# A change to a kernel

A Trainium2 kernel in raw Bass. Each change is traced through the code before it is run; then its result is given, and at the end why.

## The inputs

From the reference program:

~~~python
kernel_name = 'mk_adj_preln_d4_adj_128_38d3dd'
~~~

The reference program's inputs, by name, type and shape:

~~~text
x: float32 [64, 256, 128]
adj: float32 [256, 256]
L0_gnn_b_lin: float32 [256]
L0_gnn_a: float32 [256]
L1_gnn_Wi: float32 [128, 128]
L1_gnn_bi: float32 [128]
L1_gnn_We: float32 [256, 1]
L1_gnn_be: float32 [1]
L1_gnn_Wn: float32 [256, 128]
L1_gnn_bn: float32 [128]
L1_gnn_Wm: float32 [256, 128]
L1_gnn_bm: float32 [128]
L2_gnn_q: float32 [128, 128]
L2_gnn_k: float32 [128, 128]
L2_gnn_v: float32 [128, 128]
L3_gnn_w3_w: float32 [128, 256]
L3_gnn_w3_b: float32 [128]
L3_gnn_u3_w: float32 [128, 128]
L3_gnn_u3_b: float32 [128]
L3_gnn_w4_w: float32 [128, 256]
L3_gnn_w4_b: float32 [128]
L3_gnn_w5_w: float32 [128, 256]
L3_gnn_w5_b: float32 [128]
L3_gnn_u5_w: float32 [128, 128]
L3_gnn_u5_b: float32 [128]
~~~

## The kernel

This version passes the check below. Parts that the changes do not touch are left out, as marked.

~~~python
from contextlib import ExitStack
import concourse.bass as bass
from concourse import mybir
F32 = mybir.dt.float32
ALU = mybir.AluOpType
ACT = mybir.ActivationFunctionType
AXIS = mybir.AxisListType
P = 128
N = 256
NB = N // P
E = 256
EC = E // P
NEG_SLOPE0 = 0.2
# ... lines 14 to 17 left out
GROUPS = 4
ROWS = P // GROUPS
LOTS_B = EC * ROWS
LOTS = 2 * LOTS_B
BLOCKS = GROUPS * NB
RING = 8
ROUNDS = LOTS // RING
LEAD = 3
POST = dict(score=5, exp=6, transpose=10, copy=11, aggregate=12, tanh=14, residual=15)
PRE = dict(stats=40, norm=43, transpose=46, copy=49, project=57, evacuate=61)
# ... lines 28 to 31 left out
LN3 = dict(stats=2, norm=5, transpose=9, copy=10)
L3_AT, L3_PERIOD = 12, 22
L3 = dict(message=0, copy=2, gates=4, reset=7, update=9, candidate=10, z_gate=12, tanh=13, state=15, transpose=18, back=20)
# ... lines 35 to 45 stand in the diff
    for half in (0, LOTS_B):
        put(vector, POST, half, score=7, transpose=1.5, residual=3.4)
# ... lines 48 to 56 stand in the diff
    put(scalar, L2, 0, copy=9.6, tanh=9.6, exp=9.5)
# ... lines 58 to 74 stand in the diff
        for at in (POST["score"], POST["transpose"], PRE["stats"]):
            spare[half + at] += 1
    for at in (LN1["stats"], LN2["stats"], LN3["stats"], L1["elu"], L1["recv_elu"], L2["residual"]):
        spare[at] += 1
    for s in range(STEPS):
# ... lines 80 to 85 stand in the diff
    PAIRS = BATCHES // 2
    x_rows = x.rearrange("b (r p) d -> b p r d", p=P)
    out_rows = out.rearrange("b (r p) d -> b p r d", p=P)
# ... lines 89 to 96 left out
        def at(self, per_turn, more):
            if self.it is None:
                return per_turn * self.m + more
            return self.it * per_turn + (2 * per_turn + more)
    def need(eng, sem, value):
        if isinstance(value, int) and value <= 0:
            return
        eng.wait_ge(sem, value)
# ... lines 105 to 111 left out
    with ExitStack() as ctx:
        def sb(name, shape):
            return ctx.enter_context(nc.sbuf_tensor(name, shape, F32))
        def bank(name):
            return ctx.enter_context(nc.psum_tensor(name, [P, 512], F32))
        def sem(name):
            return ctx.enter_context(nc.semaphore(name))
        ident = sb("ident", [P, P])
# ... lines 120 to 123 left out
        A = sb("A", [P, NB, N])
        AT = sb("AT", [P, NB, N])
        a_col = sb("a_col", [P, EC])
        a_lin = sb("a_lin", [P, EC])
# ... lines 128 to 135 stand in the diff
        Wi = sb("Wi", [P, P])
        We = sb("We", [P, 2])
        be = sb("be", [P, 1])
        We_tgt_wide = sb("We_tgt_wide", [P, P])
        Wn = sb("Wn", [P, 2, P])
        Wm = sb("Wm", [P, 2, P])
        bm_half = sb("bm_half", [1, P])
        cols = sb("cols", [P, 7])
        bias3 = sb("bias3", [P, 3])
        raw2 = sb("raw2", [P, 2, P])
        Wv = sb("Wv", [P, P])
# ... lines 147 to 151 left out
        qT, kT, u3T, u5T_half = (turned[:, n, :] for n in range(4))
        X0 = sb("X0", [P, 2, NB, P])
# ... lines 154 to 160 stand in the diff
        mv0 = sb("mv0", [P, NB, 2])
        var0 = sb("var0", [P, NB])
# ... lines 163 to 187 left out
        h1T = sb("h1T", [P, 2 * N])
        exp1 = sb("exp1", [P, 2 * N])
        xhT = sb("xhT", [P, 2 * N])
        xh = sb("xh", [P, 4, P])
        src_bias = sb("src_bias", [P, 4])
        edge = sb("edge", [P, 2, NB, N])
        aggT = sb("aggT", [P, 2 * N])
        selfT = sb("selfT", [P, 2 * N])
        exp1r = sb("exp1r", [P, 2 * N])
        recvT = sb("recvT", [P, 2 * N])
        h2T = sb("h2T", [P, 2 * N])
        YT = sb("YT", [P, 2 * N])
        HV = sb("HV", [P, 4, P + 1])
# ... lines 201 to 208 left out
        rh = sb("rh", [P, 2 * N])
        cand = sb("cand", [P, 2 * N])
# ... lines 211 to 217 stand in the diff
        gp_const, dve_const, pe_const = sem("gp_const"), sem("dve_const"), sem("pe_const")
# ... lines 219 to 228 stand in the diff
        ln_stats = [sem(f"ln{n}_stats") for n in (1, 2, 3)]
        ln_mv = [sem(f"ln{n}_mv") for n in (1, 2, 3)]
        ln_eps = [sem(f"ln{n}_eps") for n in (1, 2, 3)]
        ln_rstd = [sem(f"ln{n}_rstd") for n in (1, 2, 3)]
        ln_shift = [sem(f"ln{n}_shift") for n in (1, 2, 3)]
        h_ready = [sem(f"h{n}_ready") for n in (1, 2, 3)]
        hT_psum = [sem(f"h{n}T_psum") for n in (1, 2, 3)]
        hT_ready = [sem(f"h{n}T_ready") for n in (1, 2, 3)]
        xh_psum, xh_exp, xh_min, xhT_ready = (sem(n) for n in "xh_psum xh_exp xh_min xhT_ready".split())
        edge_psum, src_ready, xh_ready, edge_tanh, edge_ready = (sem(n) for n in "edge_psum src_ready xh_ready edge_tanh edge_ready".split())
        agg1_psum, aggT_ready, selfT_ready = (sem(n) for n in "agg1_psum aggT_ready selfT_ready".split())
        recv_psum, recv_exp, recv_min, recvT_ready = (sem(n) for n in "recv_psum recv_exp recv_min recvT_ready".split())
        out1_psum, x2_ready = sem("out1_psum"), sem("x2_ready")
        y_psum, yT_ready, hv_ready, logit_psum, tanh2_ready = (sem(n) for n in "y_psum yT_ready hv_ready logit_psum tanh2_ready".split())
        exp2_ready, weight2_ready, agg2_psum, inv2_ready, x3_ready = (sem(n) for n in "exp2_ready weight2_ready agg2_psum inv2_ready x3_ready".split())
        x3_held = sem("x3_held")
        m_psum, mT_ready, r_psum, tr_ready, rh_ready, z_psum, tz_ready = (sem(n) for n in "m_psum mT_ready r_psum tr_ready rh_ready z_psum tz_ready".split())
        cand_psum, cand_ready, diff_ready, gated_ready = (sem(n) for n in "cand_psum cand_ready diff_ready gated_ready".split())
        state_ready, state_psum, state_back = (sem(n) for n in "state_ready state_psum state_back".split())
        out_ready, out_stored = sem("out_ready"), sem("out_stored")
# ... lines 249 to 258 left out
        def _(sp):
            def load(dst, src, done=loaded_rest):
                sp.dma_start(dst, src, allow_slow_non_contiguous=True).then_inc(done, 16)
            sp.sem_inc(out_stored, 16)
# ... lines 263 to 303 left out
        def _(gp):
            gp.memset(ident[:], 0.0).then_inc(gp_const, 1)
# ... lines 306 to 311 stand in the diff
                gp.tensor_tensor(minus_mean_, mean, minus_one[:, 0:width], ALU.mult)
                gp.tensor_tensor(eps_var, var_, eps[:, 0:width], ALU.add).then_inc(sem_eps, 1)
                gp.wait_ge(sem_eps, value)
                gp.tensor_tensor(rstd_, eps_var, minus_half[:, 0:width], ALU.pow).then_inc(sem_rstd, 1)
                gp.wait_ge(sem_rstd, value)
                gp.tensor_tensor(shift_, minus_mean_, rstd_, ALU.mult).then_inc(sem_shift, 1)
            def pre(value):
                norm_factors(mv0[:, :, 0], mv0[:, :, 1], var0[:], rstd0[:], minus_mean0[:], shift0[:], NB,
                             pre_mv, pre_eps, pre_rstd, pre_shift, value)
# ... lines 321 to 330 stand in the diff
                        if t == ln["stats"] and runs:
                            norm(n, turn)
            run_turns(gp, body)
        @block.vector
        def _(dve):
            def constant(ins, step, done=dve_const):
                ins.then_inc(done, 1)
                dve.wait_ge(done, step)
            def setup_layer0():
                constant(dve.memset(a_window[:], 0.0), 2)
                dve.wait_ge(loaded, 16 * LOADS0)
                dve.tensor_scalar(a_window[:, :, ROWS - 1:ROWS], a_col[:].unsqueeze(2), 1.0 - NEG_SLOPE0, None, ALU.mult)
# ... lines 343 to 353 stand in the diff
                    dve.memset(ones[:], 1.0)
                    dve.memset(HV[:, :, P:P + 1], 1.0)
                    dve.tensor_copy(We_tgt_wide[:], We[:, 1:2].to_broadcast([P, P]))
# ... lines 357 to 363 left out
                if t == SETUP_REST["vector_turned"]:
                    dve.wait_ge(pe_rest_const, 1)
                    dve.tensor_copy(turned[:, 0:3], R1[:, 0:3 * P].rearrange("p (n k) -> p n k", n=3))
                    dve.tensor_scalar(turned[:, 3], R1[:, 3 * P:4 * P], 0.5, None, ALU.mult)
                    constant(dve.tensor_copy(W345[:], R0[:, 0:3 * P].rearrange("p (n k) -> p n k", n=3)), 5, dve_rest_const)
                    constant(dve.tensor_tensor(W345[:, 0], W345[:, 0], W345[:, 1], ALU.subtract), DVE_REST_TURNED, dve_rest_const)
# ... lines 370 to 422 stand in the diff
                                                        lin_i[:, y, r:r + 1], ALU.subtract, ALU.add)
                    last.then_inc(exp_bias_ready, 1)
# ... lines 425 to 431 stand in the diff
                    dve.wait_ge(tanh0_ready, value)
                    dve.scalar_tensor_tensor(X1[:, NB * y:NB * y + NB], tanh0[:], 0.5, X0[:, y], ALU.mult,
                                             ALU.add).then_inc(x1_ready, 1)
            def stats(t, ln, n, src, pair):
                if t == ln["stats"]:
# ... lines 437 to 443 stand in the diff
                        last = dve.bn_aggr(mv[:, n, r], st[:, n, r])
                    last.then_inc(ln_mv[n], 1)
# ... lines 446 to 452 stand in the diff
                pair = turn.at(1, 0)
                if t == LN1["stats"]:
# ... lines 455 to 461 stand in the diff
                if t == L1["mask"]:
                    dve.wait_ge(edge_tanh, pair)
                    for y in range(2):
                        last = dve.scalar_tensor_tensor(edge[:, y], edge[:, y], 1.0, maskT[:], ALU.add, ALU.mult)
                    last.then_inc(edge_ready, 1)
                if t == L1["agg_copy"]:
# ... lines 468 to 474 stand in the diff
                                      ALU.add).then_inc(x2_ready, 1)
            def layer2(t, turn):
# ... lines 477 to 480 left out
                if t == L2["mask"]:
                    dve.wait_ge(exp2_ready, pair)
                    dve.tensor_tensor(weight2[:], weight2[:], AT[:].unsqueeze(1).to_broadcast([P, 2, NB, N]),
# ... lines 484 to 497 stand in the diff
            def layer3(t, turn):
                pair = turn.at(1, -1)
                if t == LN3["stats"]:
# ... lines 501 to 505 left out
                for cols_, blocks_, _, gates, step, _ in layer3_parts(turn, s):
                    if p == L3["update"]:
                        dve.wait_ge(tr_ready, step)
                        dve.scalar_tensor_tensor(rh[:, cols_], tr[:, cols_], 1.0, h3T[:, cols_], ALU.add, ALU.mult).then_inc(rh_ready, 1)
# ... lines 510 to 521 stand in the diff
                    if p == L3["back"] and s == STEPS - 1:
                        dve.wait_ge(state_psum, step)
                        dve.wait_ge(out_stored, turn.at(32, -48))
                        dve.tensor_tensor(OUT[:, blocks_], rows(gates[:, cols_]), X3_held[:, blocks_], ALU.add).then_inc(out_ready, 1)
# ... lines 526 to 550 left out
        def _(act):
            def blocks(turn, t):
                y, p = divmod(t, LOTS_B)
                row, c = divmod(p, EC)
                place, rnd = t % RING, t // RING
# ... lines 556 to 566 stand in the diff
                    act.wait_ge(pre_shift, value)
                    for r in range(NB):
                        last = act.activation(H0[:, y, r], X0[:, y, r], ACT.Relu, bias=shift0[:, r:r + 1], scale=rstd0[:, r:r + 1])
                    last.then_inc(h0_ready, 1)
                if p == PRE["copy"]:
# ... lines 572 to 582 stand in the diff
                    for r in range(NB):
                        last = act.activation(prob[:, r], S[y][:, r * N:(r + 1) * N], ACT.Exp, bias=exp_bias[:, r:r + 1],
                                              accum_out=row_sum[:, r:r + 1])
                    last.then_inc(prob_ready, 1)
                if p == POST["copy"]:
                    act.wait_ge(probT_psum, value)
                    act.activation(probT[:], PB[:].rearrange("p (r i) -> p r i", r=NB), ACT.Copy).then_inc(probT_ready, 1)
                if p == POST["tanh"]:
                    act.wait_ge(attn_psum, value)
                    act.wait_ge(half_inv_ready, value)
# ... lines 593 to 601 left out
            def layer1(t, turn):
                pair = turn.at(1, 0)
                norm(t, LN1, 0, X1, h1, pair)
                if t == LN1["copy"]:
                    act.wait_ge(hT_psum[0], pair)
# ... lines 607 to 616 stand in the diff
                        for r in range(NB):
                            n = NB * y + r
                            last = act.activation(edge[:, y, r], S[1][:, y * N:(y + 1) * N], ACT.Tanh,
                                                  bias=src_bias[:, n:n + 1], scale=0.5)
# ... lines 621 to 643 stand in the diff
                if t == L2["exp"]:
                    act.wait_ge(tanh2_ready, pair)
                    act.activation(weight2[:], logit2[:], ACT.Exp, scale=LOGIT_BOUND2).then_inc(exp2_ready, 1)
            def layer3(t, turn):
                pair = turn.at(1, -1)
                norm(t, LN3, 2, X3_held, h3, pair)
                if t == LN3["copy"]:
                    act.wait_ge(hT_psum[2], pair)
                    act.activation(h3T[:], R0[:], ACT.Copy).then_inc(hT_ready[2], 1)
# ... lines 653 to 655 left out
                for cols_, blocks_, messages, gates, step, _ in layer3_parts(turn, s):
                    if p == L3["copy"]:
                        act.wait_ge(m_psum, step)
                        act.activation(mT[:, cols_], messages[:, cols_], ACT.Copy).then_inc(mT_ready, 1)
                    if p == L3["reset"]:
                        act.wait_ge(r_psum, step)
                        act.activation(tr[:, cols_], gates[:, cols_], ACT.Tanh, bias=bias3[:, 1:2], scale=0.5).then_inc(tr_ready, 1)
                    if p == L3["z_gate"]:
                        act.wait_ge(z_psum, step)
                        act.activation(tz[:, cols_], gates[:, cols_], ACT.Tanh, bias=bias3[:, 0:1], scale=0.5).then_inc(tz_ready, 1)
                    if p == L3["tanh"]:
                        act.wait_ge(cand_psum, step)
                        act.activation(cand[:, cols_], messages[:, cols_], ACT.Tanh, bias=bias3[:, 2:3]).then_inc(cand_ready, 1)
                    if p == L3["back"] and s < STEPS - 1:
                        act.wait_ge(state_psum, step)
                        act.activation(h3[:, blocks_], rows(gates[:, cols_]), ACT.Copy).then_inc(state_back, 1)
# ... lines 672 to 692 left out
        def _(pe):
            def mm(dst, lhsT, rhs, start=True, stop=True):
                return pe.matmul(dst, lhsT, rhs, start=start, stop=stop)
            def setup_layer0():
                pe.wait_ge(gp_const, 2)
                pe.wait_ge(loaded, 16 * LOADS0)
                for j in range(NB):
                    for i in range(NB):
# ... lines 701 to 711 stand in the diff
                    pe.wait_ge(loaded_rest, 16 * LOADS_REST)
                    for n, w in enumerate((raw2[:, 0], raw2[:, 1], rawu[:, 0], rawu[:, 1])):
                        pe.transpose(R1[:, n * P:(n + 1) * P], w, ident[:])
# ... lines 715 to 718 left out
                if t == SETUP_REST["product"]:
                    pe.wait_ge(dve_rest_const, DVE_REST_TURNED)
                    mm(R0[:, 0:P], qT, kT).then_inc(pe_rest_const, 1)
                if t == SETUP_REST["ready"]:
                    pe.wait_ge(dve_rest_const, DVE_REST_ALL)
            def lot(turn, t):
                y, p = divmod(t, LOTS_B)
                row, c = divmod(p, EC)
                place, rnd = t % RING, t // RING
                if p == 0:
                    need(pe, prob_ready, turn.at(2, y - 1))
                    if y == 0:
                        need(pe, x3_ready, turn.at(1, -1))
# ... lines 732 to 744 stand in the diff
                last.then_inc(freed[place], 1)
            def pre(p, y, value, bank_read=None):
                if p == PRE["transpose"]:
                    pe.wait_ge(h0_ready, value)
# ... lines 749 to 751 left out
                if p == PRE["project"]:
                    pe.wait_ge(h0T_ready, value)
                    if bank_read is not None:
# ... lines 755 to 764 stand in the diff
                    for j in range(NB):
                        for i in range(NB):
                            last = pe.transpose(PB[:, j * N + i * P:j * N + (i + 1) * P], prob[:, i, j * P:(j + 1) * P], ident[:])
                    last.then_inc(probT_psum, 1)
                if p == POST["aggregate"]:
                    pe.wait_ge(probT_ready, value)
# ... lines 771 to 774 left out
            def turn_blocks(n, bank_):
                for r in range(4):
                    last = pe.transpose(bank_[:, r * P:(r + 1) * P], (h1, h2, h3)[n][:, r], ident[:])
                last.then_inc(hT_psum[n], 1)
            def layer1(t, turn):
                pair = turn.at(1, 0)
                if t == LN1["transpose"]:
                    pe.wait_ge(h_ready[0], pair)
# ... lines 783 to 812 stand in the diff
                        mm(S[1][:, n * P:(n + 1) * P], ones[0:1, :], bm_half[:], True, False)
                        mm(S[1][:, n * P:(n + 1) * P], recvT[:, n * P:(n + 1) * P], Wm[:, 0], False, False)
                        last = mm(S[1][:, n * P:(n + 1) * P], xhT[:, n * P:(n + 1) * P], Wm[:, 1], False, True)
                    last.then_inc(out1_psum, 1)
            def layer2(t, turn):
# ... lines 818 to 842 stand in the diff
                                          HV[:, NB * y + r], r == 0, r == NB - 1)
                    last.then_inc(agg2_psum, 1)
            def layer3(t, turn):
# ... lines 846 to 852 left out
                for cols_, blocks_, messages, gates, step, back in layer3_parts(turn, s):
                    if p == L3["message"]:
                        if s == 0:
                            pe.wait_ge(hT_ready[2], pair)
# ... lines 857 to 862 left out
                    if p == L3["gates"]:
                        pe.wait_ge(mT_ready, step)
                        mm(gates[:, cols_], W345[:, 1], mT[:, cols_], True, False)
                        mm(gates[:, cols_], u3T, h3T[:, cols_], False, True).then_inc(r_psum, 1)
                        mm(messages[:, cols_], W345[:, 2], mT[:, cols_], True, False)
                    if p == L3["candidate"]:
                        pe.wait_ge(tr_ready, step)
                        pe.matmul(gates[:, cols_], W345[:, 0], mT[:, cols_], start=False, stop=True,
                                  skip_group_check=True).then_inc(z_psum, 1)
                        pe.wait_ge(rh_ready, step)
                        mm(messages[:, cols_], u5T_half, rh[:, cols_], False, True).then_inc(cand_psum, 1)
# ... lines 874 to 881 left out
            pe.wait_ge(dve_const, DVE_CONST_ALL)
# ... lines 883 to 907 left out
def kernel(**inputs):
# ... lines 909 to 913 left out
    for name in _INS:
        a = np.ascontiguousarray(inputs[name])
        arrays[f"in_{name}"] = a
        args.append(nc.dram_tensor(f"in_{name}", a.shape, mybir.dt.from_np(a.dtype), kind="ExternalInput").ap())
# ... lines 918 to 921 left out
~~~

## The check

Each version is built for the chip and then run in the instruction-level simulator with its race detector on. The run must end, and the outputs must be finite and agree with the reference within bounds. A version can fail by a data race, a semaphore race, a deadlock, NaN or inf, wrong values, a read of memory that it has not written, or a refusal by the build. The simulator fills memory that was never written with NaN and refuses most reads of bytes that still belong to an earlier tile.

## Change 1, to the kernel above

~~~diff
--- before.py
+++ after.py
@@ -35,11 +35,12 @@
 SRC_COLS = slice(2 * N - 4, 2 * N)
 LOADS0, LOADS_REST = 3, 21
 SETUP_REST = dict(vector_raw=12, transpose=14, vector_turned=20, product=24, vector_product=30, ready=34)
-DVE_CONST_A_LIN, DVE_CONST_ALL = 4, 7
+DVE_CONST_A_LIN, DVE_CONST_ALL = 4, 9
 DVE_REST_TURNED, DVE_REST_ALL = 6, 7
-VECTOR_BLOCK, SCALAR_BLOCK = 2.63, 3.62
+VECTOR_BLOCK, VECTOR_START, SCALAR_BLOCK, POOL_BLOCK = 2.67, 0.69, 3.57, 4.5
+LARGEST = 3.4028234e38
 def stage_costs():
-    vector, scalar = [0.0] * LOTS, [0.0] * LOTS
+    vector, scalar, pool = [0.0] * LOTS, [0.0] * LOTS, [0.0] * LOTS
     def put(costs, table, at, **stages):
         for name, cost in stages.items():
             costs[at + table[name]] += cost
@@ -48,9 +49,11 @@
         put(scalar, POST, half, exp=10, copy=4.8, tanh=5)
         put(vector, PRE, half, stats=5.5, evacuate=0.6)
         put(scalar, PRE, half, norm=5, copy=2.6, evacuate=12)
+        put(pool, PRE, half, stats=20)
     for ln in (LN1, LN2, LN3):
         put(vector, ln, 0, stats=11)
         put(scalar, ln, 0, norm=10, copy=4.8)
+        put(pool, ln, 0, stats=20)
     put(vector, L1, 0, elu=10, edge_copy=1.3, mask=12, agg_copy=6, recv_elu=10, residual=6)
     put(scalar, L1, 0, exp=5.7, edge_copy=4.8, tanh=14.2, agg_copy=4.8, recv_exp=5.7)
     put(vector, L2, 0, mask=11.4, residual=11.8)
@@ -58,17 +61,21 @@
     for s in range(STEPS):
         put(vector, L3, L3_AT + s * L3_PERIOD, update=6, state=18)
         put(scalar, L3, L3_AT + s * L3_PERIOD, copy=4.8, reset=5.7, z_gate=5.7, tanh=5.7, back=4.8 if s < STEPS - 1 else 0)
-    return vector, scalar
+    return vector, scalar, pool
 def share_blocks():
-    vector, scalar = stage_costs()
-    shares, v, s = [], 0.0, 0.0
+    vector, scalar, pool = stage_costs()
+    shares, v, s, q = [], 0.0, 0.0, 0.0
     for t in range(LOTS):
-        n = min(range(1, BLOCKS), key=lambda n: max(v + (BLOCKS - n) * VECTOR_BLOCK, s + n * SCALAR_BLOCK))
-        shares.append(n)
-        v += (BLOCKS - n) * VECTOR_BLOCK + vector[t]
-        s += n * SCALAR_BLOCK + scalar[t]
+        def ends(share):
+            d, g, a = share
+            return sorted((v + VECTOR_START * (1 + d % 2) + d * VECTOR_BLOCK, q + g * POOL_BLOCK, s + a * SCALAR_BLOCK), reverse=True)
+        d, g, a = min(((d, BLOCKS - d - a, a) for d in range(1, BLOCKS) for a in range(1, BLOCKS - d)), key=ends)
+        shares.append((d, g, a))
+        v += VECTOR_START * (1 + d % 2) + d * VECTOR_BLOCK + vector[t]
+        q += g * POOL_BLOCK + pool[t]
+        s += a * SCALAR_BLOCK + scalar[t]
     return shares
-ACT_BLOCKS = share_blocks()
+SHARES = share_blocks()
 def spare_blocks():
     spare = [0] * LOTS
     for half in (0, LOTS_B):
@@ -80,6 +87,29 @@
         spare[L3_AT + s * L3_PERIOD + L3["state"]] += 2
     return spare
 SPARE_BLOCKS = spare_blocks()
+def vector_pieces(t):
+    left, held = SHARES[t][0], []
+    for _ in range(SPARE_BLOCKS[t]):
+        if left >= 2:
+            size = 2 if left >= 4 and left % 2 == 0 else 1
+            held.insert(0, (left - size, left))
+            left -= size
+    first = [(0, left - left % 2)] if left > 1 else []
+    if left % 2:
+        first.append((left - 1, left))
+    return first + held, len(first)
+PIECES = [vector_pieces(t) for t in range(LOTS)]
+def group_half(n):
+    return divmod(n, NB)
+def node(t, n):
+    row = t % LOTS_B // EC
+    g, half = group_half(n)
+    return half * P + g * ROWS + row
+def scalar_runs(y, c, n):
+    mine = [n >= BLOCKS - SHARES[y * LOTS_B + row * EC + c][2] for row in range(ROWS)]
+    edges = [row for row in range(ROWS) if mine[row] and (row == 0 or not mine[row - 1])]
+    ends = [row + 1 for row in range(ROWS) if mine[row] and (row == ROWS - 1 or not mine[row + 1])]
+    return list(zip(edges, ends))
 def gnn_stack(nc, x, adj, L0_b, L0_a, L1_Wi, L1_bi, L1_We, L1_be, L1_Wn, L1_bn, L1_Wm, L1_bm, L2_q, L2_k, L2_v,
               L3_w3_w, L3_w3_b, L3_u3_w, L3_u3_b, L3_w4_w, L3_w4_b, L3_w5_w, L3_w5_b, L3_u5_w, L3_u5_b, out):
     BATCHES = x.shape[0]
@@ -128,8 +158,12 @@
         a_lin_wide = sb("a_lin_wide", [P, EC, P])
         a_window = sb("a_window", [P, EC, 2 * ROWS - 1])
         b0_col = sb("b0_col", [P, EC])
-        w_lin = sb("w_lin", [P, 3])
-        w2_lin_wide = sb("w2_lin_wide", [P, P])
+        AT_minus = sb("AT_minus", [P, N])
+        w_lin = sb("w_lin", [P, 4])
+        w_lin4 = sb("w_lin4", [P, 4])
+        w2_lin = sb("w2_lin", [P, 1])
+        by_max = sb("by_max", [P, EC, 2, NB, P])
+        lin_w = sb("lin_w", [P, 2, NB, P])
         A_bias = sb("A_bias", [P, NB, N])
         maskT = sb("maskT", [P, NB, N])
         maskT_tmp = sb("maskT_tmp", [P, NB, N])
@@ -154,7 +188,7 @@
         H0 = sb("H0", [P, 2, NB, P])
         H0T = sb("H0T", [P, 2, N])
         U = sb("U", [P, 2, EC, N])
-        V = sb("V", [P, 2, EC, N])
+        W = sb("W", [P, 2, EC, N])
         lin_i = sb("lin_i", [P, 2, NB])
         ring = sb("ring", [P, RING, GROUPS, NB * N])
         st0 = sb("st0", [P, NB, 6])
@@ -211,7 +245,7 @@
         diff = sb("diff", [P, 2 * N])
         gated = sb("gated", [P, 2 * N])
         S = [bank("S0"), bank("S1")]
-        V_bank = [bank("V0"), bank("V1")]
+        W_bank = [bank("W0"), bank("W1")]
         PA, PB = bank("PA"), bank("PB")
         R0, R1 = bank("R0"), bank("R1")
         loaded = sem("loaded")
@@ -219,10 +253,12 @@
         loaded_rest, dve_rest_const, pe_rest_const = sem("loaded_rest"), sem("dve_rest_const"), sem("pe_rest_const")
         by_dve = [sem(f"by_dve{n}") for n in range(RING)]
         by_act = [sem(f"by_act{n}") for n in range(RING)]
+        by_pool = [sem(f"by_pool{n}") for n in range(RING)]
+        mask_ones, mask_set, pool_begun = sem("mask_ones"), sem("mask_set"), sem("pool_begun")
         freed = [sem(f"freed{n}") for n in range(RING)]
         x_loaded, pre_stats, pre_mv, pre_eps, pre_rstd = (sem(n) for n in "x_loaded pre_stats pre_mv pre_eps pre_rstd".split())
         pre_shift, h0_ready, h0T_psum, h0T_ready = (sem(n) for n in "pre_shift h0_ready h0T_psum h0T_ready".split())
-        uv_psum, u_ready, v_ready = (sem(n) for n in "uv_psum u_ready v_ready".split())
+        uw_psum, u_ready, w_ready = (sem(n) for n in "uw_psum u_ready w_ready".split())
         max_ready, exp_bias_ready, prob_ready = (sem(n) for n in "max_ready exp_bias_ready prob_ready".split())
         probT_psum, probT_ready, inv_ready, half_inv_ready = (sem(n) for n in "probT_psum probT_ready inv_ready half_inv_ready".split())
         attn_psum, tanh0_ready, x1_ready = (sem(n) for n in "attn_psum tanh0_ready x1_ready".split())
@@ -306,6 +342,15 @@
             gp.wait_ge(gp_const, 1)
             gp.affine_select(out=ident[:], in_=ident[:], compare_op=ALU.not_equal, fill=1.0, base=0,
                              pattern=[[-1, P]], channel_multiplier=1).then_inc(gp_const, 1)
+            gp.memset(by_max[:], 1.0).then_inc(mask_ones, 1)
+            gp.wait_ge(mask_ones, 1)
+            for y in range(2):
+                for c in range(EC):
+                    for n in range(BLOCKS):
+                        g, half = group_half(n)
+                        for first, end in scalar_runs(y, c, n):
+                            last = gp.memset(by_max[:, c, y, half, g * ROWS + first:g * ROWS + end], 0.0)
+            last.then_inc(mask_set, 1)
             gp.wait_ge(dve_const, 1)
             def norm_factors(mean, var_, eps_var, rstd_, minus_mean_, shift_, width, sem_in, sem_eps, sem_rstd, sem_shift, value):
                 gp.wait_ge(sem_in, value)
@@ -321,10 +366,28 @@
             def norm(n, turn):
                 norm_factors(mv[:, n, :, 0], mv[:, n, :, 1], var[:, n], rstd[:, n], minus_mean[:, n], shift[:, n], 4,
                              ln_mv[n], ln_eps[n], ln_rstd[n], ln_shift[n], turn.at(1, -(n // 2)))
+            def blocks(turn, t):
+                y, p = divmod(t, LOTS_B)
+                row, c = divmod(p, EC)
+                place, rnd = t % RING, t // RING
+                d, count, _ = SHARES[t]
+                if p == 0:
+                    gp.wait_ge(u_ready, turn.at(2, y + 1))
+                    gp.wait_ge(w_ready, turn.at(2, y + 1))
+                need(gp, freed[place], turn.at(ROUNDS, rnd))
+                gp.sem_inc(pool_begun, 1)
+                for n in range(d, d + count):
+                    g, half = group_half(n)
+                    i = node(t, n)
+                    last = gp.tensor_scalar(ring[:, place, g, half * N:(half + 1) * N], W[:, y, c], LARGEST,
+                                            U[:, y, c, i:i + 1], ALU.min, ALU.max)
+                last.then_inc(by_pool[place], 1)
             pre(1)
             def body(turn):
                 for t in range(LOTS):
                     y, p = divmod(t, LOTS_B)
+                    if turn.has_main:
+                        blocks(turn, t)
                     if p == PRE["stats"] and turn.has_main and (y == 0 or turn.pre_next):
                         pre(turn.at(2, y + 2))
                     for n, (ln, runs) in enumerate(((LN1, turn.has_l12), (LN2, turn.has_l12), (LN3, turn.has_l3))):
@@ -343,11 +406,19 @@
                 constant(dve.tensor_scalar(a_lin[:], a_col[:], NEG_SLOPE0, None, ALU.mult), 3)
                 constant(dve.tensor_copy(a_lin_wide[:], a_lin[:].unsqueeze(2).to_broadcast([P, EC, P])), DVE_CONST_A_LIN)
                 dve.wait_ge(pe_const, 1)
+                dve.tensor_scalar(AT_minus[:], R0[:, N:2 * N], -1.0, None, ALU.mult)
                 constant(dve.tensor_copy(AT[:], R0[:].rearrange("p (r i) -> p r i", r=NB)), 5)
                 dve.wait_ge(pe_const, 2)
-                constant(dve.tensor_copy(w_lin[:], R1[:, 0:3]), 6)
-                dve.tensor_copy(w2_lin_wide[:], w_lin[:, 1:2].to_broadcast([P, P]))
-                constant(dve.tensor_scalar(A_bias[:], A[:], w_lin[:, 2:3], None, ALU.add), DVE_CONST_ALL)
+                constant(dve.tensor_copy(w_lin[:], R1[:, 0:4]), 6)
+                dve.tensor_tensor(w2_lin[:], w_lin[:, 1:2], w_lin[:, 2:3], ALU.add)
+                constant(dve.tensor_scalar(w_lin4[:], w_lin[:], (1.0 - NEG_SLOPE0) / NEG_SLOPE0, None, ALU.mult), 7)
+                dve.tensor_scalar(A_bias[:], A[:], w_lin[:, 3:4], None, ALU.add)
+                dve.wait_ge(mask_set, 1)
+                wide = lin_w[:].rearrange("p y r i -> p (y r i)")
+                constant(dve.scalar_tensor_tensor(wide, by_max[:, 0].rearrange("p y r i -> p (y r i)"), w_lin4[:, 1:2],
+                                                  w2_lin[:].to_broadcast([P, 2 * NB * P]), ALU.mult, ALU.add), 8)
+                constant(dve.scalar_tensor_tensor(wide, by_max[:, 1].rearrange("p y r i -> p (y r i)"), w_lin4[:, 2:3],
+                                                  wide, ALU.mult, ALU.add), DVE_CONST_ALL)
             def setup_rest(t):
                 if t == SETUP_REST["vector_raw"]:
                     dve.wait_ge(loaded_rest, 16 * LOADS_REST)
@@ -370,53 +441,62 @@
                 if t == SETUP_REST["vector_product"]:
                     dve.wait_ge(pe_rest_const, 2)
                     constant(dve.tensor_copy(G[:], R0[:, 0:P]), DVE_REST_ALL, dve_rest_const)
-            lot = dict(blocks=0, done=0)
+            lot = dict(pieces=[], done=0)
             def start_lot(turn, t):
-                lot.update(turn=turn, t=t, blocks=BLOCKS - ACT_BLOCKS[t], done=0)
+                pieces, at_once = PIECES[t]
+                lot.update(turn=turn, t=t, pieces=pieces, done=0)
                 need(dve, freed[t % RING], turn.at(ROUNDS, t // RING))
                 if t % LOTS_B == 0:
-                    y = t // LOTS_B
-                    dve.wait_ge(u_ready, turn.at(2, y + 1))
-                    dve.wait_ge(v_ready, turn.at(2, y + 1))
-                while lot["done"] < max(1, lot["blocks"] - SPARE_BLOCKS[t]):
-                    one_block()
-            def one_block():
-                if lot["done"] == lot["blocks"]:
+                    dve.wait_ge(u_ready, turn.at(2, t // LOTS_B + 1))
+                while lot["done"] < at_once:
+                    one_piece()
+            def one_piece():
+                if lot["done"] == len(lot["pieces"]):
                     return
-                y, p = divmod(lot["t"], LOTS_B)
+                t = lot["t"]
+                y, p = divmod(t, LOTS_B)
                 row, c = divmod(p, EC)
-                place = lot["t"] % RING
-                g, half = divmod(lot["done"], NB)
-                i = half * P + g * ROWS + row
-                block_ = dve.tensor_scalar(ring[:, place, g, half * N:(half + 1) * N], V[:, y, c],
-                                           U[:, y, c, i:i + 1], 0.0, ALU.add, ALU.max)
+                place = t % RING
+                first, end = lot["pieces"][lot["done"]]
+                g, half = group_half(first)
+                w = W_bank[y][:, c * N:(c + 1) * N]
+                if end - first == 1:
+                    i = node(t, first)
+                    piece = dve.tensor_tensor(ring[:, place, g, half * N:(half + 1) * N],
+                                              U[:, y, c, i:i + 1].to_broadcast([P, N]), w, ALU.max)
+                else:
+                    groups = (end - first) // NB
+                    u = U[:, y, c].rearrange("p (h g w) -> p g h w", h=NB, g=GROUPS)[:, g:g + groups, :, row]
+                    piece = dve.tensor_tensor(ring[:, place, g:g + groups].rearrange("p g (h j) -> p g h j", h=NB),
+                                              u.unsqueeze(3).to_broadcast([P, groups, NB, N]),
+                                              w.unsqueeze(1).unsqueeze(1).to_broadcast([P, groups, NB, N]), ALU.max)
                 lot["done"] += 1
-                if lot["done"] == lot["blocks"]:
-                    block_.then_inc(by_dve[place], 1)
+                if lot["done"] == len(lot["pieces"]):
+                    piece.then_inc(by_dve[place], 1)
             def finish_lot():
-                while lot["done"] < lot["blocks"]:
-                    one_block()
+                while lot["done"] < len(lot["pieces"]):
+                    one_piece()
             def pre(p, y, value):
                 if p == PRE["stats"]:
                     dve.wait_ge(x_loaded, value * 16)
                     for r in range(NB):
                         last = dve.bn_stats(st0[:, r], X0[:, y, r])
                     last.then_inc(pre_stats, 1)
-                    one_block()
+                    one_piece()
                     dve.wait_ge(pre_stats, value)
                     dve.memset(wait_carrier[:], 0.0)
                     for r in range(NB):
                         last = dve.bn_aggr(mv0[:, r], st0[:, r])
                     last.then_inc(pre_mv, 1)
                 if p == PRE["evacuate"]:
-                    dve.wait_ge(uv_psum, value)
+                    dve.wait_ge(uw_psum, value)
                     dve.tensor_copy(lin_i[:, y], PA[:, N:N + NB])
             def post(p, y, value, lots_done):
                 if p == POST["score"]:
                     dve.wait_ge(freed[RING - 1], lots_done)
                     dve.tensor_reduce(neg_max[:], S[y][:].rearrange("p (r j) -> p r j", r=NB), AXIS.X, ALU.max,
                                       negate=True).then_inc(max_ready, 1)
-                    one_block()
+                    one_piece()
                     dve.wait_ge(max_ready, value)
                     for r in range(NB):
                         last = dve.scalar_tensor_tensor(exp_bias[:, r:r + 1], neg_max[:, r:r + 1], lin_i[:, y, r:r + 1],
@@ -425,7 +505,7 @@
                 if p == POST["transpose"]:
                     dve.wait_ge(prob_ready, value)
                     dve.reciprocal(inv_sum[:], row_sum[:]).then_inc(inv_ready, 1)
-                    one_block()
+                    one_piece()
                     dve.wait_ge(inv_ready, value)
                     dve.tensor_scalar(half_inv[:], inv_sum[:], 0.5, None, ALU.mult).then_inc(half_inv_ready, 1)
                 if p == POST["residual"]:
@@ -437,7 +517,7 @@
                     for r in range(4):
                         last = dve.bn_stats(st[:, n, r], src[:, r])
                     last.then_inc(ln_stats[n], 1)
-                    one_block()
+                    one_piece()
                     dve.wait_ge(ln_stats[n], pair)
                     dve.memset(wait_carrier[:], 0.0)
                     for r in range(4):
@@ -446,7 +526,7 @@
             def elu(bank_, bias, exp_, dst, sem_exp, sem_min, sem_out, turn):
                 dve.wait_ge(sem_exp, turn.at(1, 0))
                 dve.tensor_scalar(exp_[:], exp_[:], 1.0, 1.0, ALU.min, ALU.subtract).then_inc(sem_min, 1)
-                one_block()
+                one_piece()
                 dve.wait_ge(sem_min, turn.at(1, 0))
                 dve.scalar_tensor_tensor(dst[:], bank_[:], bias, exp_[:], ALU.add, ALU.max).then_inc(sem_out, 1)
             def layer1(t, turn):
@@ -455,7 +535,7 @@
                     dve.wait_ge(x1_ready, turn.at(2, 0))
                 stats(t, LN1, 0, X1, pair)
                 if t == L1["elu"]:
-                    elu(V_bank[1], cols[:, 0:1], exp1, xhT, xh_exp, xh_min, xhT_ready, turn)
+                    elu(W_bank[1], cols[:, 0:1], exp1, xhT, xh_exp, xh_min, xhT_ready, turn)
                 if t == L1["edge_copy"]:
                     dve.wait_ge(edge_psum, pair)
                     dve.tensor_scalar(src_bias[:], PA[:, SRC_COLS], be[:], 0.5, ALU.add, ALU.mult).then_inc(src_ready, 1)
@@ -468,7 +548,7 @@
                     dve.wait_ge(agg1_psum, pair)
                     dve.tensor_tensor(selfT[:], xhT[:], S[1][:], ALU.mult).then_inc(selfT_ready, 1)
                 if t == L1["recv_elu"]:
-                    elu(V_bank[1], cols[:, 1:2], exp1r, recvT, recv_exp, recv_min, recvT_ready, turn)
+                    elu(W_bank[1], cols[:, 1:2], exp1r, recvT, recv_exp, recv_min, recvT_ready, turn)
                 if t == L1["residual"]:
                     dve.wait_ge(out1_psum, pair)
                     dve.tensor_tensor(X2[:], S[1][:].rearrange("p (r d) -> p r d", r=4), X1[:],
@@ -484,14 +564,14 @@
                                       ALU.mult).then_inc(weight2_ready, 1)
                 if t == L2["residual"]:
                     dve.wait_ge(agg2_psum, pair)
-                    for y, bank_ in enumerate((S[0], V_bank[0])):
+                    for y, bank_ in enumerate((S[0], W_bank[0])):
                         sums = bank_[:, 0:NB * (P + 1)].rearrange("p (r d) -> p r d", r=NB)
                         last = dve.reciprocal(inv2[:, NB * y:NB * y + NB], sums[:, :, P])
                     last.then_inc(inv2_ready, 1)
-                    one_block()
+                    one_piece()
                     dve.wait_ge(inv2_ready, pair)
                     for n in range(4):
-                        bank_, r = (S[0], V_bank[0])[n // NB], n % NB
+                        bank_, r = (S[0], W_bank[0])[n // NB], n % NB
                         last = dve.scalar_tensor_tensor(X3[:, n], bank_[:, r * (P + 1):r * (P + 1) + P], inv2[:, n:n + 1],
                                                         X2[:, n], ALU.mult, ALU.add)
                     last.then_inc(x3_ready, 1)
@@ -510,12 +590,12 @@
                     if p == L3["state"]:
                         dve.wait_ge(cand_ready, step)
                         dve.tensor_tensor(diff[:, cols_], cand[:, cols_], h3T[:, cols_], ALU.subtract).then_inc(diff_ready, 1)
-                        one_block()
+                        one_piece()
                         dve.wait_ge(diff_ready, step)
                         dve.wait_ge(tz_ready, step)
                         dve.scalar_tensor_tensor(gated[:, cols_], tz[:, cols_], 1.0, diff[:, cols_], ALU.add,
                                                  ALU.mult).then_inc(gated_ready, 1)
-                        one_block()
+                        one_piece()
                         dve.wait_ge(gated_ready, step)
                         dve.scalar_tensor_tensor(h3T[:, cols_], gated[:, cols_], 0.5, h3T[:, cols_], ALU.mult,
                                                  ALU.add).then_inc(state_ready, 1)
@@ -556,11 +636,11 @@
                 need(act, freed[place], turn.at(ROUNDS, rnd))
                 if p == 0:
                     act.wait_ge(u_ready, turn.at(2, y + 1))
-                for n in range(BLOCKS - ACT_BLOCKS[t], BLOCKS):
-                    g, half = divmod(n, NB)
-                    i = half * P + g * ROWS + row
-                    last = act.activation(ring[:, place, g, half * N:(half + 1) * N], V_bank[y][:, c * N:(c + 1) * N], ACT.Relu,
-                                          bias=U[:, y, c, i:i + 1])
+                for n in range(BLOCKS - SHARES[t][2], BLOCKS):
+                    g, half = group_half(n)
+                    i = node(t, n)
+                    last = act.activation(ring[:, place, g, half * N:(half + 1) * N], W_bank[y][:, c * N:(c + 1) * N], ACT.Relu,
+                                          bias=U[:, y, c, i:i + 1], scale=-1.0)
                 last.then_inc(by_act[place], 1)
             def pre(p, y, value):
                 if p == PRE["norm"]:
@@ -572,11 +652,11 @@
                     act.wait_ge(h0T_psum, value)
                     act.activation(H0T[:, y], PA[:, 0:N], ACT.Copy).then_inc(h0T_ready, 1)
                 if p == PRE["evacuate"]:
-                    act.wait_ge(uv_psum, value)
+                    act.wait_ge(uw_psum, value)
                     for c in range(EC):
                         last = act.activation(U[:, y, c], PB[:, c * N:(c + 1) * N], ACT.Identity, bias=b0_col[:, c:c + 1])
                     last.then_inc(u_ready, 1)
-                    act.activation(V[:, y], V_bank[y][:].rearrange("p (c n) -> p c n", c=EC), ACT.Copy).then_inc(v_ready, 1)
+                    act.activation(W[:, y], W_bank[y][:].rearrange("p (c n) -> p c n", c=EC), ACT.Copy).then_inc(w_ready, 1)
             def post(p, y, value):
                 if p == POST["exp"]:
                     act.wait_ge(exp_bias_ready, value)
@@ -607,10 +687,10 @@
                     act.activation(h1T[:], S[1][:], ACT.Copy).then_inc(hT_ready[0], 1)
                 if t == L1["exp"]:
                     act.wait_ge(xh_psum, pair)
-                    act.activation(exp1[:], V_bank[1][:], ACT.Exp, bias=cols[:, 0:1]).then_inc(xh_exp, 1)
+                    act.activation(exp1[:], W_bank[1][:], ACT.Exp, bias=cols[:, 0:1]).then_inc(xh_exp, 1)
                 if t == L1["edge_copy"]:
                     act.wait_ge(edge_psum, pair)
-                    act.activation(xh[:], V_bank[1][:].rearrange("p (r d) -> p r d", r=4), ACT.Copy).then_inc(xh_ready, 1)
+                    act.activation(xh[:], W_bank[1][:].rearrange("p (r d) -> p r d", r=4), ACT.Copy).then_inc(xh_ready, 1)
                 if t == L1["tanh"]:
                     act.wait_ge(src_ready, pair)
                     for y in range(2):
@@ -621,23 +701,23 @@
                     last.then_inc(edge_tanh, 1)
                 if t == L1["agg_copy"]:
                     act.wait_ge(agg1_psum, pair)
-                    act.activation(aggT[:], V_bank[1][:], ACT.Copy).then_inc(aggT_ready, 1)
+                    act.activation(aggT[:], W_bank[1][:], ACT.Copy).then_inc(aggT_ready, 1)
                 if t == L1["recv_exp"]:
                     act.wait_ge(recv_psum, pair)
-                    act.activation(exp1r[:], V_bank[1][:], ACT.Exp, bias=cols[:, 1:2]).then_inc(recv_exp, 1)
+                    act.activation(exp1r[:], W_bank[1][:], ACT.Exp, bias=cols[:, 1:2]).then_inc(recv_exp, 1)
             def layer2(t, turn):
                 pair = turn.at(1, 0)
                 norm(t, LN2, 1, X2, h2, pair)
                 if t == LN2["copy"]:
                     act.wait_ge(hT_psum[1], pair)
-                    act.activation(h2T[:], V_bank[0][:], ACT.Copy).then_inc(hT_ready[1], 1)
+                    act.activation(h2T[:], W_bank[0][:], ACT.Copy).then_inc(hT_ready[1], 1)
                 if t == L2["copy"]:
                     act.wait_ge(y_psum, pair)
                     act.activation(YT[:], S[0][:], ACT.Copy).then_inc(yT_ready, 1)
-                    act.activation(HV[:, :, 0:P], V_bank[0][:].rearrange("p (r d) -> p r d", r=4), ACT.Copy).then_inc(hv_ready, 1)
+                    act.activation(HV[:, :, 0:P], W_bank[0][:].rearrange("p (r d) -> p r d", r=4), ACT.Copy).then_inc(hv_ready, 1)
                 if t == L2["tanh"]:
                     act.wait_ge(logit_psum, pair)
-                    for y, bank_ in enumerate((S[0], V_bank[0])):
+                    for y, bank_ in enumerate((S[0], W_bank[0])):
                         last = act.activation(logit2[:, y], bank_[:].rearrange("p (r n) -> p r n", r=NB), ACT.Tanh,
                                               scale=float(P) ** -0.5 / LOGIT_BOUND2)
                     last.then_inc(tanh2_ready, 1)
@@ -701,11 +781,12 @@
                         last = pe.transpose(R0[:, j * N + i * P:j * N + (i + 1) * P], A[:, i, j * P:(j + 1) * P], ident[:])
                 last.then_inc(pe_const, 1)
                 pe.wait_ge(dve_const, DVE_CONST_A_LIN)
-                for j in range(2):
-                    for c in range(EC):
-                        mm(R1[:, j:j + 1], A[:, c, j * P:(j + 1) * P], a_lin[:, c:c + 1], c == 0, c == EC - 1)
                 for c in range(EC):
-                    last = mm(R1[:, 2:3], a_lin_wide[:, c], b0_col[:, c:c + 1], c == 0, c == EC - 1)
+                    mm(R1[:, 0:1], A[:, c, 0:P], a_lin[:, c:c + 1], c == 0, c == EC - 1)
+                for c in range(EC):
+                    mm(R1[:, 1 + c:2 + c], A[:, c, P:2 * P], a_lin[:, c:c + 1])
+                for c in range(EC):
+                    last = mm(R1[:, 3:4], a_lin_wide[:, c], b0_col[:, c:c + 1], c == 0, c == EC - 1)
                 last.then_inc(pe_const, 1)
             def setup_rest(t):
                 if t == SETUP_REST["transpose"]:
@@ -732,13 +813,14 @@
                     elif turn.has_l12:
                         pe.wait_ge(x2_ready, turn.at(1, 0))
                     pe.wait_ge(h0T_ready, turn.at(2, y + 1))
-                    pe.matmul(S[y][:].rearrange("p (r j) -> p r j", r=NB), w2_lin_wide[:],
-                              H0T[:, y].unsqueeze(1).to_broadcast([P, NB, N]), start=True, stop=False,
-                              skip_group_check=True)
+                    for r in range(NB):
+                        pe.matmul(S[y][:, r * N:(r + 1) * N], lin_w[:, y, r], H0T[:, y], start=r == 0, stop=False,
+                                  skip_group_check=True)
                     pe.matmul(S[y][:].rearrange("p (r j) -> p r j", r=NB), ident[:], A_bias[:], start=False, stop=False,
                               skip_group_check=True)
                 pe.wait_ge(by_dve[place], turn.at(ROUNDS, rnd + 1))
                 pe.wait_ge(by_act[place], turn.at(ROUNDS, rnd + 1))
+                pe.wait_ge(by_pool[place], turn.at(ROUNDS, rnd + 1))
                 for g in range(GROUPS):
                     last = pe.matmul(S[y][g * ROWS:(g + 1) * ROWS, :], a_window[:, c, ROWS - 1 - row:2 * ROWS - 1 - row],
                                      ring[:, place, g], start=False, stop=p == LOTS_B - 1, skip_group_check=True)
@@ -755,10 +837,10 @@
                         pe.wait_ge(*bank_read)
                     for r in range(NB):
                         mm(PA[:, N + r:N + r + 1], H0T[:, y, r * P:(r + 1) * P], w_lin[:, 0:1])
-                    for j, bank_ in enumerate((PB, V_bank[y])):
+                    for j, bank_ in enumerate((PB, W_bank[y])):
                         for c in range(EC):
-                            last = mm(bank_[:, c * N:(c + 1) * N], AT[:, j, c * P:(c + 1) * P], H0T[:, y])
-                    last.then_inc(uv_psum, 1)
+                            last = mm(bank_[:, c * N:(c + 1) * N], (AT[:, 0], AT_minus)[j][:, c * P:(c + 1) * P], H0T[:, y])
+                    last.then_inc(uw_psum, 1)
             def post(p, y, value):
                 if p == POST["transpose"]:
                     pe.wait_ge(prob_ready, value)
@@ -783,30 +865,30 @@
                     turn_blocks(0, S[1])
                 if t == L1["project"]:
                     pe.wait_ge(hT_ready[0], pair)
-                    mm(V_bank[1][:], Wi[:], h1T[:]).then_inc(xh_psum, 1)
+                    mm(W_bank[1][:], Wi[:], h1T[:]).then_inc(xh_psum, 1)
                 if t == L1["edge_terms"]:
                     pe.wait_ge(xhT_ready, pair)
                     mm(S[1][:], We_tgt_wide[:], xhT[:])
                     for n in range(4):
                         mm(PA[:, SRC_COLS.start + n:SRC_COLS.start + n + 1], xhT[:, n * P:(n + 1) * P], We[:, 0:1])
                     for n in range(4):
-                        last = pe.transpose(V_bank[1][:, n * P:(n + 1) * P], xhT[:, n * P:(n + 1) * P], ident[:])
+                        last = pe.transpose(W_bank[1][:, n * P:(n + 1) * P], xhT[:, n * P:(n + 1) * P], ident[:])
                     last.then_inc(edge_psum, 1)
                 if t == L1["aggregate"]:
                     pe.wait_ge(xh_ready, pair)
                     pe.wait_ge(edge_ready, pair)
                     for y in range(2):
                         for r in range(NB):
-                            mm(V_bank[1][:, y * N:(y + 1) * N], xh[:, NB * y + r], edge[:, y, r], r == 0, r == NB - 1)
+                            mm(W_bank[1][:, y * N:(y + 1) * N], xh[:, NB * y + r], edge[:, y, r], r == 0, r == NB - 1)
                     for y in range(2):
                         for r in range(NB):
                             last = mm(S[1][:, y * N:(y + 1) * N], ones[:], edge[:, y, r], r == 0, r == NB - 1)
                     last.then_inc(agg1_psum, 1)
                 if t == L1["receive"]:
                     pe.wait_ge(aggT_ready, pair)
-                    mm(V_bank[1][:], Wn[:, 0], aggT[:], True, False)
+                    mm(W_bank[1][:], Wn[:, 0], aggT[:], True, False)
                     pe.wait_ge(selfT_ready, pair)
-                    mm(V_bank[1][:], Wn[:, 1], selfT[:], False, True).then_inc(recv_psum, 1)
+                    mm(W_bank[1][:], Wn[:, 1], selfT[:], False, True).then_inc(recv_psum, 1)
                 if t == L1["out"]:
                     pe.wait_ge(recvT_ready, pair)
                     for n in range(4):
@@ -818,25 +900,25 @@
                 pair = turn.at(1, 0)
                 if t == LN2["transpose"]:
                     pe.wait_ge(h_ready[1], pair)
-                    turn_blocks(1, V_bank[0])
+                    turn_blocks(1, W_bank[0])
                 if t == L2["project"]:
                     pe.wait_ge(hT_ready[1], pair)
                     pe.wait_ge(prob_ready, turn.at(2, 1 if turn.has_main else 0))
                     mm(S[0][:], G[:], h2T[:])
                     for n in range(4):
-                        last = mm(V_bank[0][:, n * P:(n + 1) * P], h2T[:, n * P:(n + 1) * P], Wv[:])
+                        last = mm(W_bank[0][:, n * P:(n + 1) * P], h2T[:, n * P:(n + 1) * P], Wv[:])
                     last.then_inc(y_psum, 1)
                 if t == L2["scores"]:
                     pe.wait_ge(yT_ready, pair)
                     pe.wait_ge(hv_ready, pair)
-                    for y, bank_ in enumerate((S[0], V_bank[0])):
+                    for y, bank_ in enumerate((S[0], W_bank[0])):
                         for r in range(NB):
                             n = NB * y + r
                             last = mm(bank_[:, r * N:(r + 1) * N], h2T[:, n * P:(n + 1) * P], YT[:, y * N:(y + 1) * N])
                     last.then_inc(logit_psum, 1)
                 if t == L2["aggregate"]:
                     pe.wait_ge(weight2_ready, pair)
-                    for y, bank_ in enumerate((S[0], V_bank[0])):
+                    for y, bank_ in enumerate((S[0], W_bank[0])):
                         for i in range(NB):
                             for r in range(NB):
                                 last = mm(bank_[:, i * (P + 1):(i + 1) * (P + 1)], weight2[:, y, r, i * P:(i + 1) * P],
~~~

### Trace

1. The diff in order.
 - Constants: `DVE_CONST_ALL` 7→9, new costs, `LARGEST`.
 - Each lot's 8 blocks split three ways, `SHARES[t]=(d,g,a)`. New `vector_pieces`, `node`, `scalar_runs`.
 - SBUF: `V`→`W` (now −v). New `AT_minus`, `w_lin4`, `w2_lin`, `by_max`, `lin_w`; `w_lin` becomes 4 wide, `w2_lin_wide` goes.
 - PSUM: `V_bank`→`W_bank`.
 - Semaphores: `by_pool` ×8, `mask_ones`, `mask_set`, `pool_begun`; `uv_psum`/`v_ready`→`uw_psum`/`w_ready`.
 - GpSimd: mask setup, and ring blocks per lot.
 - DVE: new constants; pieces by `tensor_tensor` max of `U` and `W_bank`.
 - ACT: fewer blocks, `scale=-1.0`.
 - PE: `w_lin` by chunk, per-half `lin_w` matmuls, wait on `by_pool`, `AT_minus` projection.

2. Is the algebra preserved? Formerly every block held relu(u+v). With w=−v, max(u,w)=relu(u+v)−v, so DVE and GpSimd blocks lack 0.8·a·v_j. ACT computes relu(−w+u), which is unchanged. `w_lin` carries 0.2·a, and `(1.0 - NEG_SLOPE0) / NEG_SLOPE0` is 4, giving 0.8·a. `lin_w` = `w2_lin` + by_max[c=0]·w_lin4[1] + by_max[c=1]·w_lin4[2], with `w2_lin` the sum of columns 1 and 2. Column 3 feeds `A_bias` as column 2 did. The missing term returns exactly.

3. Does the mask point at the right rows? Block n gives g, half; node i = half·128+g·32+row. The mask zeroes `by_max[:, c, y, half, g * ROWS + first:...]` where n ≥ 8−a for t = y·64+row·2+c, matching `range(BLOCKS - SHARES[t][2], BLOCKS)`. In `lin_w[:, y, r]`, stationary column i gives output partition i, and r selects S columns r·256. A score row also lies at partition g·32+row. For n=7, row 31: half 1, g 3, index 127, in bounds.

4. Are shares non-empty and blocks covered once? a runs 1..7−d, so g=8−d−a≥1; d=7 gives no candidate and d=1 allows a up to 6. DVE takes 0..d−1, GpSimd d..d+g−1, ACT the rest. `last` is always bound. Pieces: d=4 with spare 1 gives (0,2) then held (2,4); d=3 with spare 1 gives (0,2),(2,3); d=2 with spare 1 gives (0,1),(1,2); d=5 with spare 0 gives (0,4),(4,5). Every multi-block piece starts even and has even length. The last piece increments `by_dve`, and `finish_lot` drains held ones.

5. Wide-piece shapes: `U` as p g h w with w=32, taken at `row`, gives offsets h·128+g·32+row, equal to `node`. Output is [P, groups, 2, 256], `w` broadcasts over the first two free dims. Three free dims appear; the Trainium skill names the layout as three 3-D patterns, and an operand carries step/count pairs beside its partitions. One tensor input is PSUM, the other SBUF, which the PSUM page permits.

6. GpSimd operands: `W`, `U`, `ring` are all SBUF, so no PSUM is touched. min with 3.4028234e38 leaves finite W alone; max with the U column gives max(u,w). No inf appears.

7. Setup order. GpSimd: memset 1.0, increment `mask_ones`, wait 1, zero disjoint runs, increment `mask_set`; none of this waits on DVE. DVE steps continue 5, 6, 7, 8, 9: `w2_lin` and `w_lin4` follow step 6's wait; step 7's wait precedes the first `lin_w` write; step 8's wait precedes the in-place second. `w2_lin` itself has no increment, but it precedes step 7's instruction on the strict FIFO VectorE queue, and that instruction's completion is awaited. `AT_minus` precedes step 5 similarly. PE waits `DVE_CONST_ALL`=9. The count agrees.

8. PSUM bits. `R1[:, 0:1]` finishes before columns 1 and 2 start; column 3 accumulates last with no start between its two matmuls. In S, r=0 has start True and clears the bank's bits; r=1 with start False finds columns 256..511 clear and overwrites. `A_bias` then adds to all 512 columns. No stale sum remains.

9. Could the three-way ring deadlock? GpSimd `blocks(t)` waits `freed[place]` at 16 per turn, round rnd: turn 0, t=0..7 skip; t=8 needs 1; t=127 needs 15, the values DVE uses. It then runs the `PRE`/norm stages of t, the same place where DVE runs its stats after `start_lot`. `u_ready` and `w_ready` at t=0 need 1, at t=64 need 2; ACT's evacuation of the previous half supplies both. The prologue's `pre(1)` comes before the loop. No reversed order is visible. `pool_begun` has no waiter, so it can neither hang nor race.

10. Are `U`, `W`, `W_bank` overwritten too early? PE now waits `by_pool` next to `by_dve` and `by_act` for each lot. U[1] and W[1] are rewritten after `uw_psum` at PE's p=57 of half 0, long after the previous turn's lot 127 was awaited. U[0], in half 1, follows lots 0..63. DVE's new read of `W_bank[y]` is covered by `by_dve` exactly where ACT's read is covered by `by_act`. First read: DVE waits `u_ready`, which ACT raises after waiting `uw_psum`, which follows PE's last `W_bank` write.

11. Who else touches `W_bank[y]` while DVE reads it? ACT reads it in its own blocks, and once more for the `W` copy after `u_ready`. Nothing orders DVE and ACT here. Both are reads, so no value depends on their order; yet the Trainium skill's PSUM page says that on silicon ScalarE-read with VectorE-read in one bank and quadrant raises `PSUM_COLLISION`. The old code gave DVE the SBUF copy `V`, so this pair is new. The check is a simulator with a race detector over unordered accesses; whether it counts two reads is not settled by the printed code. This stays open as the main risk.

12. Space: about 7 KiB per partition is added and half a KiB removed; the total cannot be formed from the printed lines. The 11 added semaphores remain modest against the 256 on the core, of which some are reserved.

13. Forecast: arithmetic, masks, counts and waits all close. The riskiest new access is DVE's read of `W_bank[y]`, closed against PE's writes by `dve.wait_ge(u_ready, ...)` and `by_dve`. Its overlap with ACT's read is harmless to values and would matter only if read pairs are reported as a bank conflict. A pass is the likelier result, with B the chief alternative.

Verdict before the run: it passes the check (chance of passing: 69 in 100).

### Result

The version failed with a data race.

~~~text
PsumBankConflict: PSUM bank conflict (core 0): DVE READ(W0) and the earlier Activation READ(W0) both use PSUM bank 2, partitions 0-31, and nothing orders them: the earlier instruction is Activation instruction #6 and engine DVE is only synchronized with Activation instructions through #5.
Prior Instruction I-4756 : ACT Activation out=[dt.float32@W_set:[[1024, 128], [1, 512]]] in=[dt.float32@W0_set:[[512, 128], [1, 512]], 0, 1, 0] func=ActivationFunctionType.Copy  update:S[w_ready]++1
Current Instruction I-2714 : DVE TensorTensor wait:S[u_ready]>=1 out=[dt.float32@ring_set:[[16384, 128], [1, 512]]] in=[dt.float32@U_set:[[1024, 128], [128, 2], [0, 256]], dt.float32@W0_set:[[512, 128], [1, 1], [0, 2], [1, 256]]] op=AluOpType.max 
~~~

## Trying a fix

Step 11 found it: instruction 4756 is the `W` copy reading W0 after `u_ready`; 2714 is a DVE piece reading W0 on `u_ready>=1`. Lot-wise ACT blocks also overlap, so waiting on `w_ready` alone is insufficient; DVE needs SBUF `W`, as it had `V`.

~~~diff
--- before.py
+++ after.py
@@ -449,4 +449,5 @@
                 if t % LOTS_B == 0:
                     dve.wait_ge(u_ready, turn.at(2, t // LOTS_B + 1))
+                    dve.wait_ge(w_ready, turn.at(2, t // LOTS_B + 1))
                 while lot["done"] < at_once:
                     one_piece()
@@ -460,5 +461,5 @@
                 first, end = lot["pieces"][lot["done"]]
                 g, half = group_half(first)
-                w = W_bank[y][:, c * N:(c + 1) * N]
+                w = W[:, y, c]
                 if end - first == 1:
                     i = node(t, first)
~~~

Ring pieces leave `W_bank` to ACT, as before the change, and `w_ready` orders the SBUF copy before their reads; `by_dve` still orders those reads before `W` is rewritten. The [P, N] shape is unchanged, and both SBUF inputs start at partition 0. No space or semaphore is added, and the wait needs nothing from DVE that comes later. The remaining risk is a second fault in the new constants, GpSimd blocks or held pieces that this early stop hid. Chance of passing: 86 in 100.

The patched version passed the check.

The run confirms that the patched version passes; it was not run on a chip. The patch cures the fault by leaving the ring blocks' reads of `W_bank` to ACT alone. It gives up DVE's direct bank read, one part of the change. "DVE needs SBUF `W`" is too strong: ACT's blocks could read `W` instead, after `w_ready`, with DVE waiting for it too. Neither hunk was run alone.

## Why change 1 failed

The message states the rule: two engines whose accesses to one PSUM bank, in the same partitions, are unordered conflict, and two reads count. Before the change ACT read the bank in the same places, but DVE's blocks read the SBUF copy `V`, after waiting for `v_ready`.

A chip would be harmed where the reads overlap: the Trainium skill's PSUM page has ScalarE-read with VectorE-read measured to raise `PSUM_COLLISION`, with wrong data read. This kernel on a chip: not run.

The trace in hindsight. Step 11 found both the copy and ACT's blocks, and cited the PSUM page's collision rule. It went wrong at "Both are reads, so no value depends on their order". Step 13 then called the overlap "harmless to values". That contradicts the page just cited, which says that colliding readers mostly get wrong data.

Step 11 also left open whether read pairs count. The first run shows that the check reports an unordered pair of reads in one PSUM bank; the patched version, in which DVE's pieces read `W`, passes.

Step 10's closure by `u_ready` and `by_dve` holds against PE's writes; it does not order DVE's reads of `W_bank` against the `W` copy that ACT issues after `u_ready`. The counts in steps 4 and 7 hold.

To carry over. When a change moves one engine's read from an SBUF copy to the PSUM bank, list every other engine that reads or writes that bank and find a wait between each pair; two unordered reads by ScalarE and VectorE in one PSUM bank and 32-partition quadrant are already a fault.
